# A change to a kernel

A Trainium2 kernel in Tile for eight cores. Each change is traced through the code before it is run; then its result is given, and at the end why.

## The inputs

From the reference program:

~~~python
kernel_name = 'mk_flamingo_gated_d1_seqx_r4_3920bf'
~~~

The reference program's inputs, by name, type and shape, before any split over the cores:

~~~text
x: bfloat16 [8, 100, 512]
ctx_2048: bfloat16 [8, 361, 512]
g_xattn: bfloat16 [1]
g_ffn: bfloat16 [1]
L0_xattn_Wq: bfloat16 [512, 512]
L0_xattn_bq: bfloat16 [512]
L0_xattn_Wkv: bfloat16 [512, 1024]
L0_xattn_bkv: bfloat16 [1024]
L0_xattn_Wp: bfloat16 [512, 512]
L0_xattn_bp: bfloat16 [512]
L0_ffn_Wg: bfloat16 [16, 512]
L0_ffn_W1: bfloat16 [16, 352, 512]
L0_ffn_W3: bfloat16 [16, 352, 512]
L0_ffn_W2: bfloat16 [16, 512, 352]
L0_ffn_Ws1: bfloat16 [704, 512]
L0_ffn_Ws3: bfloat16 [704, 512]
L0_ffn_Ws2: bfloat16 [512, 704]
~~~

## The kernel

This version passes the check below.

~~~python
import math
from contextlib import ExitStack
import numpy as np
import concourse.bass as bass
import concourse.tile as tile
from concourse import mybir
AF = mybir.ActivationFunctionType
ALU = mybir.AluOpType
AX = mybir.AxisListType
ET = mybir.EngineType
F32 = mybir.dt.float32
BF = mybir.dt.bfloat16
FH = mybir.dt.float16
I16 = mybir.dt.int16
ALLC = ("core_a", "core_b", "hbm")
GROUPS = [list(range(8))]
T = 100
TH = (64, 36)
NH = (512, 288)
M = 361
NK = 8 * M
NKP = 23 * 128
LN255 = math.log(255.0)
LHI = float(np.float16(LN255))
LLO = float(np.float16(LN255 - LHI))
MAGIC = 1536.0
def input_shard_spec():
    return {
        "x": (ALLC, None, None),
        "ctx_2048": (ALLC, None, None),
        "L0_ffn_W1": (ALLC, None, None),
        "L0_ffn_W3": (ALLC, None, None),
        "L0_ffn_W2": (ALLC, None, None),
        "L0_ffn_Ws1": (ALLC, None),
        "L0_ffn_Ws3": (ALLC, None),
        "L0_ffn_Ws2": (None, ALLC),
    }
class Runner:
    def __init__(self, gen, now):
        self.gen, self.ready, self.done = gen, now, False
    def run(self, now):
        while not self.done and self.ready <= now:
            try:
                self.ready = max(self.ready, now - 0.7) + next(self.gen)
            except StopIteration:
                self.done = True
    def finish(self):
        for _ in self.gen:
            pass
        self.done = True
def kernel(tc, ins, outs):
    nc = tc.nc
    ins = {k: (v if isinstance(v, bass.AP) else v[tuple(slice(None) for _ in v.shape)]) for k, v in ins.items()}
    out = outs[0][:, :, :]
    V, S, G, PE, SY = nc.vector, nc.scalar, nc.gpsimd, nc.tensor, nc.sync
    sel_np = np.zeros((8, 16, 2, 128), np.float32)
    for r in range(8):
        for e in range(2):
            sel_np[r, 2 * r + e, e, :] = 0.5
    sel_dram = nc.inline_tensor(sel_np.reshape(8, 16 * 256), "selhot")
    pid = nc.gpsimd.partition_id()
    with ExitStack() as es:
        P = es.enter_context(tc.sbuf_pool(name="persist", bufs=1))
        la_es = ExitStack()
        LA = la_es.enter_context(tc.sbuf_pool(name="loads", bufs=1))
        cin = ins["ctx_2048"].rearrange("b m c -> (b m) c")
        xin = ins["x"].rearrange("b m c -> (b m) c")
        row = lambda ap: ap.rearrange("(o n) -> o n", o=1)
        cond = LA.tile([128, 3, 512], BF, name="cond")
        SY.dma_start(out=cond[:, 0:2, :], in_=cin[0:256, :].rearrange("(t p) c -> p t c", p=128))
        nc.scalar.dma_start(out=cond[0:105, 2, :], in_=cin[256:361, :])
        xs = P.tile([T, 512], BF, name="xs")
        nc.scalar.dma_start(out=xs[:], in_=xin)
        wkv_d = ins["L0_xattn_Wkv"].rearrange("(k p) n -> p k n", p=128)
        wk = LA.tile([128, 4, 512], BF, name="wk")
        wv = LA.tile([128, 4, 512], BF, name="wv")
        wq = LA.tile([128, 4, 512], BF, name="wq")
        SY.dma_start(out=wk[:], in_=wkv_d[:, :, 0:512])
        brow = P.tile([1, 2048], BF, name="brow")
        nc.scalar.dma_start(out=brow[:, 512:1536], in_=row(ins["L0_xattn_bkv"]))
        nc.scalar.dma_start(out=brow[:, 0:512], in_=row(ins["L0_xattn_bq"]))
        SY.dma_start(out=wq[:], in_=ins["L0_xattn_Wq"].rearrange("(k p) n -> p k n", p=128))
        SY.dma_start(out=wv[:], in_=wkv_d[:, :, 512:1024])
        SY.dma_start(out=brow[:, 1536:2048], in_=row(ins["L0_xattn_bp"]))
        gt = P.tile([128, 2], BF, name="gt")
        SY.dma_start(out=gt[:, 0:1], in_=row(ins["g_xattn"]).to_broadcast((128, 1)))
        SY.dma_start(out=gt[:, 1:2], in_=row(ins["g_ffn"]).to_broadcast((128, 1)))
        wg = P.tile([16, 512], BF, name="wg")
        SY.dma_start(out=wg[:], in_=ins["L0_ffn_Wg"])
        xsb = P.tile([TH[1], 512], BF, name="xsb")
        SY.dma_start(out=xsb[:], in_=xin[TH[0]:T, :])
        wp = P.tile([64, 8, 512], BF, name="wp")
        SY.dma_start(out=wp[:], in_=ins["L0_xattn_Wp"].rearrange("(r p) n -> p r n", p=64))
        ws13n = P.tile([88, 2, 512], BF, name="ws13n")
        SY.dma_start(out=ws13n[:, 0, :], in_=ins["L0_ffn_Ws1"])
        SY.dma_start(out=ws13n[:, 1, :], in_=ins["L0_ffn_Ws3"])
        ws2n = P.tile([128, 4, 88], BF, name="ws2n")
        SY.dma_start(out=ws2n[:], in_=ins["L0_ffn_Ws2"].rearrange("(k p) i -> p k i", p=128))
        sel32 = P.tile([16, 256], F32, name="sel32")
        idf = LA.tile([128, 128], F32, name="idf")
        idb = P.tile([128, 128], BF, name="idb")
        idh = P.tile([128, 128], FH, name="idh")
        wrm = LA.tile([128, 512], BF, name="wrm")
        ones1 = P.tile([1, 512], BF, name="ones1")
        onesk = P.tile([128, 32], FH, name="onesk")
        epsn = P.tile([128, 1], F32, name="epsn")
        KVn = LA.tile([128, 3, 8, 2, 64], FH, name="KVn")
        Qn = LA.tile([T, 8, 2, 64], FH, name="Qn")
        tg = P.tile([128, 2], F32, name="tg")
        selh = P.tile([16, 2, 128], FH, name="selh")
        KT = P.tile([128, 8, M], FH, name="KT")
        VT = P.tile([64, 8, M], FH, name="VT")
        vam = P.tile([64, 8], F32, name="vam")
        vam4 = P.tile([128, 4], F32, name="vam4")
        QTs = P.tile([128, 8, T], FH, name="QTs")
        RK = P.tile([128, NKP], FH, name="RK")
        RV = P.tile([64, NKP], FH, name="RV")
        rvm = P.tile([64, 8], F32, name="rvm")
        QT = P.tile([128, 8, T], FH, name="QT")
        QA = P.tile([128, 800], FH, name="QA")
        QN = P.tile([128, 800], FH, name="QN")
        QB = P.tile([128, 64], FH, name="QB")
        Mn = [P.tile([128, 128], FH, name=f"Mn{i}") for i in range(2)]
        Ms = P.tile([64, 128], FH, name="Ms")
        W13T = P.tile([128, 2, 2, 4, 352], BF, name="W13T")
        W2T = P.tile([128, 2, 3, 512], BF, name="W2T")
        Ws13T = P.tile([128, 2, 4, 88], BF, name="Ws13T")
        Ws2T = P.tile([88, 512], BF, name="Ws2T")
        WgT = P.tile([128, 4, 16], BF, name="WgT")
        hT = [P.tile([128, 7, NH[h]], BF, name=f"hT{h}") for h in range(2)]
        cT = LA.tile([128, 4, M], BF, name="cT")
        Vn = P.tile([128, 23, 64], FH, name="Vn")
        sv = P.tile([64, 4], F32, name="sv")
        OT = [P.tile([64, NH[h]], FH, name=f"OT{h}") for h in range(2)]
        RO = [P.tile([64, 8, TH[h]], FH, name=f"RO{h}") for h in range(2)]
        x2 = [P.tile([TH[h], 512], F32, name=f"x2{h}") for h in range(2)]
        xTn = [P.tile([128, 4, TH[h]], FH, name=f"xTn{h}") for h in range(2)]
        XA = [P.tile([128, 8, 4, TH[h]], FH, name=f"XA{h}") for h in range(2)]
        wT = [P.tile([16, TH[h]], FH, name=f"wT{h}") for h in range(2)]
        WA = [P.tile([16, 8, TH[h]], FH, name=f"WA{h}") for h in range(2)]
        wB = [P.tile([128, 2, NH[h]], FH, name=f"wB{h}") for h in range(2)]
        NP = (1, 2)
        Y = [[P.tile([128, 8, 4 // NP[h], TH[h]], BF, name=f"Y{h}{p}") for p in range(NP[h])] for h in range(2)]
        A2 = [[P.tile([128, 8, 4 // NP[h], TH[h]], BF, name=f"A2{h}{p}") for p in range(NP[h])] for h in range(2)]
        x3 = [[P.tile([TH[h], 512 // NP[h]], BF, name=f"x3{h}{p}") for p in range(NP[h])] for h in range(2)]
        FN = [[P.tile([TH[h], 8, 512 // NP[h]], BF, name=f"FN{h}{p}") for p in range(NP[h])] for h in range(2)]
        def rstd(sp, mv, n):
            ve = sp.tile([128, 1], F32, tag="lnve", name="lnve")
            V.tensor_scalar(ve[0:n, :], mv, 1e-5, None, op0=ALU.add)
            rs = sp.tile([128, 1], F32, tag="lnrs", name="lnrs")
            G.tensor_tensor(rs[0:n, :], ve[0:n, :], epsn[0:n, :], op=ALU.pow)
            return rs
        with tc.sbuf_pool(name="wa", bufs=3) as wa, tc.psum_pool(name="pmm", bufs=4) as pmm, tc.psum_pool(name="ptr", bufs=3) as ptr, \
                tc.psum_pool(name="pwr", bufs=1) as po, tc.manual_schedule(engines={ET.PE, ET.Activation, ET.DVE, ET.Pool}):
            smt = lambda shape, dt, nm: ptr.tile(shape, dt, tag="tr", name=nm)
            mmt = lambda nm: pmm.tile([128, 512], F32, tag="mm", name=nm)
            warm = po.tile([128, 512], F32, tag="o", name="warm")
            def dummy(k):
                for _ in range(k):
                    PE.matmul(warm[:], wrm[:, 0:128], wrm[:], start=True, stop=True)
            V.memset(wrm[:], 0.0)
            V.memset(epsn[:], -0.5)
            G.memset(idf[:], 0.0)
            G.affine_select(out=idf[:], in_=idf[:], compare_op=ALU.not_equal, fill=1.0, base=0, pattern=[[-1, 128]], channel_multiplier=1)
            V.memset(KVn[:].rearrange("p t s h d -> p (t s h) d")[:, :, 32:64], 1.0)
            V.tensor_copy(idb[:], idf[:])
            V.tensor_copy(idh[:], idf[:])
            V.memset(ones1[:], 1.0)
            V.memset(onesk[:], 1.0)
            G.memset(Qn[:], 0.0)
            G.memset(RK[:, NK:NKP], 0.0)
            G.memset(RV[:, NK:NKP], 0.0)
            G.memset(QB[:], 0.0)
            G.dma_start(out=sel32[:], in_=sel_dram[bass.ds(pid, 1), :].rearrange("o (p f) -> (o p) f", p=16))
            dummy(9)
            for t in range(3):
                n = 128 if t < 2 else 105
                pt = smt([128, 4, 128], BF, "ptb")
                for k in range(4):
                    PE.transpose(pt[:, k, 0:n], cond[0:n, t, k * 128:(k + 1) * 128], idb[0:n, 0:n])
                S.copy(cT[:, :, t * 128:t * 128 + n], pt[:, :, 0:n])
            dummy(5)
            st = wa.tile([T, 6], F32, name="lnst")
            V.bn_stats(st[:], xs[:])
            mv = wa.tile([T, 2], F32, name="lnmv")
            V.bn_aggr(mv[:], st[:])
            rs = rstd(wa, mv[:, 1:2], T)
            xn = wa.tile([T, 512], FH, name="xn")
            V.tensor_scalar(xn[:], xs[:], mv[:, 0:1], rs[0:T, :], op0=ALU.subtract, op1=ALU.mult)
            ks_ = [128, 128, 105]
            pk = [mmt("pk")[:] for _ in range(3)]
            pq = mmt("pq")[0:T, :]
            def k_mm(t):
                n = ks_[t]
                for k in range(4):
                    PE.matmul(pk[t][0:n, :], cT[:, k, t * 128:t * 128 + n], wk[:, k, :], start=(k == 0), stop=False)
                PE.matmul(pk[t][0:n, :], ones1[:, 0:n], brow[:, 512:1024], start=False, stop=True)
            k_mm(0)
            xT = wa.tile([128, 4, T], FH, name="xT")
            pt = smt([128, 8, 128], FH, "pt")
            for k in range(4):
                PE.transpose(pt[:, k, 0:T], xn[:, k * 128:(k + 1) * 128], idh[0:T, 0:T])
            S.copy(xT[:], pt[:, 0:4, 0:T])
            k_mm(1)
            for k in range(4):
                PE.matmul(pq, xT[:, k, :], wq[:, k, :], start=(k == 0), stop=False)
            PE.matmul(pq, ones1[:, 0:T], brow[:, 0:512], start=False, stop=True)
            qf = wa.tile([T, 512], F32, name="qf")
            S.copy(qf[:], pq)
            k_mm(2)
            qa = {}
            def q_red(i, src, n):
                am = wa.tile([128, 16], F32, tag="qam", name="qam", bufs=4)
                V.tensor_reduce(am[0:n, :], src.rearrange("p (h d) -> p h d", d=32), axis=AX.X, op=ALU.max, apply_absolute_value=True)
                qa[i] = [src, n, am]
            def q_sc(i, scale):
                src, n, am = qa[i]
                sc = wa.tile([128, 16], F32, tag="qsc", name="qsc", bufs=4)
                V.tensor_scalar(sc[0:n, :], am[0:n, :], scale / 127.0, 1e-8, op0=ALU.mult, op1=ALU.max)
                iv = wa.tile([128, 16], F32, tag="qiv", name="qiv", bufs=4)
                V.reciprocal(iv[0:n, :], sc[0:n, :])
                if scale != 1.0:
                    V.tensor_scalar(iv[0:n, :], iv[0:n, :], scale, None, op0=ALU.mult)
                qa[i] = [src, n, sc, iv]
            def q_round(i, E):
                src, n, sc, iv = qa[i]
                ti = wa.tile([128, 512], I16, tag="qti", name="qti", bufs=4)
                E.tensor_tensor(ti[0:n, :].rearrange("p (h d) -> p h d", d=32), src.rearrange("p (h d) -> p h d", d=32),
                                iv[0:n, :].unsqueeze(2).to_broadcast((n, 16, 32)), op=ALU.mult)
                qa[i].append(ti)
            def q_scale(i, E, dst):
                src, n, sc, iv, ti = qa[i]
                E.tensor_tensor(dst, ti[0:n, :].rearrange("p (h d) -> p h d", d=32), sc[0:n, :].unsqueeze(2).to_broadcast((n, 16, 32)), op=ALU.mult)
            kd = lambda t: KVn[0:ks_[t], t].rearrange("p s h d -> p (s h) d")[:, :, 0:32]
            def k_tr(t):
                n = ks_[t]
                ptk = smt([128, 8, 128], FH, "ptk")
                for s in range(8):
                    PE.transpose(ptk[:, s, 0:n], KVn[0:n, t, s].rearrange("p h d -> p (h d)"), idh[0:n, 0:n])
                S.copy(KT[:, :, t * 128:t * 128 + n], ptk[:, :, 0:n])
            def v_max(j, pv):
                V.tensor_reduce(vam4[:, j:j + 1], pv[:, 0:M], axis=AX.X, op=ALU.max, apply_absolute_value=True)
            def v_mm(j):
                pv = mmt("pv")
                for k in range(4):
                    PE.matmul(pv[:, 0:M], wv[:, k, j * 128:(j + 1) * 128], cT[:, k, :], start=(k == 0), stop=False)
                PE.matmul(pv[:, 0:M], brow[:, 1024 + 128 * j:1152 + 128 * j], ones1[:, 0:M], start=False, stop=True)
                return pv
            def v_ev(j, pv):
                for hh in range(2):
                    S.copy(VT[:, 2 * j + hh, :], pv[64 * hh:64 * hh + 64, 0:M])
            RKv = RK[:, 0:NK].rearrange("p (r f) -> p r f", r=8)
            RVv = RV[:, 0:NK].rearrange("p (r f) -> p r f", r=8)
            with tc.collective(replica_groups=GROUPS, shared_outs=[RK[:], QT[:], RV[:], rvm[:]], sems=5) as cc:
                a2a = "R P S F -> S P R F"
                q_red(0, pk[0], 128)
                q_sc(0, 1.0)
                q_round(0, V)
                q_red(1, pk[1], 128)
                q_scale(0, V, kd(0))
                k_tr(0)
                q_sc(1, 1.0)
                q_red(3, qf[:], T)
                q_round(1, V)
                q_sc(3, 1.0 / math.sqrt(32.0))
                q_round(3, G)
                q_scale(1, V, kd(1))
                q_scale(3, G, Qn[:].rearrange("p s h d -> p (s h) d")[:, :, 0:32])
                pv0 = v_mm(0)
                v_ev(0, pv0)
                k_tr(1)
                cc.remote_dma_broadcast_einops(RKv[:, :, 0:256], KT[:, :, 0:256], remote_sem=cc.sems[1], rearrange=a2a)
                q_red(2, pk[2][0:105, :], 105)
                q_sc(2, 1.0)
                q_round(2, V)
                q_scale(2, V, kd(2))
                pv1 = v_mm(1)
                v_ev(1, pv1)
                ptq = smt([128, 8, 128], FH, "ptq")
                for s in range(8):
                    PE.transpose(ptq[:, s, 0:T], Qn[:, s, :, :].rearrange("p h d -> p (h d)"), idh[0:T, 0:T])
                S.copy(QTs[:], ptq[:, :, 0:T])
                cc.remote_dma_broadcast_einops(QT[:], QTs[:], remote_sem=cc.sems[0], rearrange=a2a)
                pv2 = v_mm(2)
                k_tr(2)
                cc.remote_dma_broadcast_einops(RKv[:, :, 256:361], KT[:, :, 256:361], remote_sem=cc.sems[4], rearrange=a2a)
                v_max(0, pv0)
                v_max(1, pv1)
                v_ev(2, pv2)
                v_max(2, pv2)
                pv3 = v_mm(3)
                v_ev(3, pv3)
                v_max(3, pv3)
                dummy(5)
                for hh in range(2):
                    S.copy(vam[:].rearrange("p (j h) -> p h j", h=2)[:, hh, :], vam4[64 * hh:64 * hh + 64, :])
                cc.remote_dma_broadcast_einops(RVv, VT[:], remote_sem=cc.sems[2], rearrange=a2a)
                cc.remote_dma_broadcast_einops(rvm[:].unsqueeze(2), vam[:].unsqueeze(2), remote_sem=cc.sems[3], rearrange=a2a)
                cc.wait_inc(cc.sems[0], 16, acquire=[QT[:]])
                cc.wait_inc(cc.sems[1], 16, acquire=[RK[:]])
                cc.wait_inc(cc.sems[4], 16, acquire=[RK[:]])
                cc.wait_inc(cc.sems[2], 16, acquire=[RV[:]])
                cc.wait_inc(cc.sems[3], 16, acquire=[rvm[:]])
            for mt in Mn + [Ms]:
                G.memset(mt[:], 0.0)
                for h in range(2):
                    rows = slice(0, 128) if mt is not Ms else slice(32 * h, 32 * h + 32)
                    G.memset(mt[rows, 64 * h + 34:64 * h + 35], LHI)
                    G.memset(mt[rows, 64 * h + 35:64 * h + 36], LLO)
        ps_es = ExitStack()
        pst = ps_es.enter_context(tc.psum_pool(name="pst", bufs=2))
        psm = ps_es.enter_context(tc.psum_pool(name="psm", bufs=3))
        po = ps_es.enter_context(tc.psum_pool(name="po", bufs=1))
        def small_weights(i):
            if i == 0:
                S.activation(tg[:], gt[:], AF.Tanh)
                G.tensor_copy(selh[:], sel32[:].rearrange("p (e f) -> p e f", e=2))
                return
            pw = pst.tile([128, 1024], BF, tag="st", name="pws")
            if i in (1, 2):
                wi = i - 1
                for k in range(4):
                    PE.transpose(pw[:, k * 88:(k + 1) * 88], ws13n[:, wi, k * 128:(k + 1) * 128], idb[0:88, 0:88])
                V.tensor_copy(Ws13T[:, wi], pw[:, 0:352].rearrange("p (k i) -> p k i", k=4))
            else:
                for k in range(4):
                    PE.transpose(pw[0:88, k * 128:(k + 1) * 128], ws2n[:, k, :], idb[:])
                V.tensor_scalar(Ws2T[:], pw[0:88, 0:512], 0.5, None, op0=ALU.mult)
                pw = pst.tile([128, 1024], BF, tag="st", name="pwg")
                for k in range(4):
                    PE.transpose(pw[:, k * 16:(k + 1) * 16], wg[:, k * 128:(k + 1) * 128], idb[0:16, 0:16])
                S.copy(WgT[:], pw[:, 0:64].rearrange("p (k i) -> p k i", k=4))
        la_es.close()
        tc.no_sync_barrier()
        for wi, nm in enumerate(("L0_ffn_W1", "L0_ffn_W3")):
            for e in range(2):
                SY.dma_start_transpose(out=W13T[:, wi, e], in_=ins[nm][e])
        for e in range(2):
            SY.dma_start_transpose(out=W2T[:, e, 0:2, :], in_=ins["L0_ffn_W2"][e][:, 0:256])
            SY.dma_start_transpose(out=W2T[:, e, 2:3, :], in_=ins["L0_ffn_W2"][e][:, 224:352])
        man = ExitStack()
        man.enter_context(tc.manual_schedule(engines={ET.PE, ET.Activation, ET.DVE, ET.Pool}))
        wb = es.enter_context(tc.sbuf_pool(name="wb", bufs=2))
        shared = RO + XA + WA + A2[0] + A2[1] + FN[0] + FN[1]
        gate = {}
        def c_gen(h, cc, alloc):
            n = TH[h]
            xres = xs[0:n, :] if h == 0 else xsb[:]
            sm = cc.sems[5 * h:5 * h + 3]
            cc.remote_dma_broadcast_einops(RO[h][:], OT[h][:].rearrange("p (s f) -> p s f", s=8), remote_sem=sm[0], rearrange="R P S F -> S P R F")
            cc.wait_inc(sm[0], 16, acquire=[RO[h][:]])
            yield 2.2
            py = alloc([128, 512], F32)
            for r in range(8):
                c0 = 64 * (r % 2)
                PE.matmul(py[c0:c0 + n, :], RO[h][:, r, :], wp[:, r, :], start=(r < 2), stop=(r == 7), tile_position=(0, c0))
                if r == 3:
                    yield 0.6
            PE.matmul(py[0:n, :], ones1[:, 0:n], brow[:, 1536:2048], start=False, stop=True, tile_position=(0, 0))
            yield 0.3
            yo = wb.tile([64, 512], F32, tag="yo", name="yo", bufs=1)
            S.activation(yo[0:n, :], py[64:64 + n, :], AF.Copy, scale=tg[0:n, 0:1])
            G.tensor_tensor(yo[0:n, :], yo[0:n, :], xres, op=ALU.add)
            yield 1.6
            V.scalar_tensor_tensor(x2[h][:], py[0:n, :], tg[0:n, 0:1], yo[0:n, :], op0=ALU.mult, op1=ALU.add)
            yield 0.3
            st = wb.tile([128, 6], F32, tag="st6", name="st6")
            V.bn_stats(st[0:n, :], x2[h][:])
            yield 0.3
            mv = wb.tile([128, 2], F32, tag="mv2", name="mv2")
            V.bn_aggr(mv[0:n, :], st[0:n, :])
            yield 0.2
            rs = rstd(wb, mv[0:n, 1:2], n)
            yield 1.5
            xn2 = wb.tile([128, 512], FH, tag="xn2", name="xn2")
            V.tensor_scalar(xn2[0:n, :], x2[h][:], mv[0:n, 0:1], rs[0:n, :], op0=ALU.subtract, op1=ALU.mult)
            yield 0.9
            pt = alloc([128, 4, 128], FH)
            for k in range(4):
                PE.transpose(pt[:, k, 0:n], xn2[0:n, k * 128:(k + 1) * 128], idh[0:n, 0:n])
            S.copy(xTn[h][:], pt[:, :, 0:n])
            cc.remote_dma_broadcast_einops(XA[h][:].rearrange("p r c t -> p r (c t)"), xTn[h][:].rearrange("p c t -> p (c t)"), remote_sem=sm[1], repeat="R p f -> S p R f")
            cc.wait_inc(sm[1], 16, acquire=[XA[h][:]])
            yield 1.3
            pl = alloc([128, 16], F32)[0:n, 0:16]
            for k in range(4):
                PE.matmul(pl, xTn[h][:, k, :], WgT[:, k, :], start=(k == 0), stop=(k == 3))
            yield 0.3
            t16 = lambda nm: wb.tile([128, 16], F32, tag="g" + nm, name="g" + nm)[0:n, :]
            t1 = lambda nm: wb.tile([128, 1], F32, tag="g" + nm, name="g" + nm)[0:n, :]
            t8 = lambda nm: wb.tile([128, 8], F32, tag="g" + nm, name="g" + nm)[0:n, :]
            lm = t1("lm")
            V.tensor_reduce(lm, pl, axis=AX.X, op=ALU.max, negate=True)
            gm = t8("gm")
            V.memset(gm, -1.0)
            pe, es_ = t16("pe"), t1("es")
            S.activation(pe, pl, AF.Exp, bias=lm, accum_out=es_)
            yield 0.3
            p4 = lambda ap: ap.rearrange("p (g f) -> p g f", g=4)
            V.tensor_reduce(gm[:, 0:4], p4(pe), axis=AX.X, op=ALU.max)
            yield 0.2
            g8 = t8("g8")
            V.max(g8, gm)
            yield 0.2
            gk = wb.tile([128, 4], F32, tag="ggk", name="ggk")[0:n, :]
            V.tensor_scalar(gk, gm[:, 0:4], g8[:, 1:2], None, op0=ALU.is_ge)
            er = t1("er")
            V.reciprocal(er, es_)
            yield 0.2
            mk = t16("mk")
            V.scalar_tensor_tensor(p4(mk), p4(pe), 1.0, gk.unsqueeze(2).to_broadcast((n, 4, 4)), op0=ALU.add, op1=ALU.mult)
            pn = t16("pn")
            V.tensor_scalar(pn, pe, er, None, op0=ALU.mult)
            yield 0.2
            m8 = t8("m8")
            V.max(m8, mk)
            yield 0.2
            wt = wb.tile([128, 16], FH, tag="gwt", name="gwt")[0:n, :]
            V.scalar_tensor_tensor(wt, mk, m8[:, 3:4], pn, op0=ALU.is_ge, op1=ALU.mult)
            gate[h] = wt
        def c_gate(h, cc, alloc):
            n = TH[h]
            sm = cc.sems[5 * h:5 * h + 3]
            wt = gate[h]
            pw = alloc([16, 128], FH)[0:16, 0:n]
            PE.transpose(pw, wt, idh[0:n, 0:n])
            S.copy(wT[h][:], pw)
            cc.remote_dma_broadcast_einops(WA[h][:], wT[h][:], remote_sem=sm[2], repeat="R p t -> S p R t")
            cc.wait_inc(sm[2], 16, acquire=[WA[h][:]])
            yield 1.6
            for e in range(2):
                pb = (alloc if h else alloc_b)([128, 512], F32)
                PE.matmul(pb[:, 0:NH[h]], selh[:, e, :], WA[h][:].rearrange("p r t -> p (r t)"), start=True, stop=True)
                S.copy(wB[h][:, e, :], pb[:, 0:NH[h]])
                yield 0.3
        def open_cc():
            return es.enter_context(tc.collective(replica_groups=GROUPS, shared_outs=[t[:] for t in shared], sems=12))
        def st1_gen(h, ic, alloc):
            N = NH[h]
            e, i3 = divmod(ic, 3)
            n = 88 if ic == 6 else 128
            o3 = (0, 128, 224)[i3]
            ps = []
            for wi in range(2):
                p = alloc(wi)
                for k in range(4):
                    w = Ws13T[:, wi, k, :] if ic == 6 else W13T[:, wi, e, k, o3:o3 + 128]
                    PE.matmul(p[0:n, 0:N], w, XA[h][:, :, k, :], start=(k == 0), stop=(k == 3))
                    if k % 2 == 1:
                        yield 2 * N / 1950.0
                ps.append(p)
            th = wb.tile([128, 512], FH, tag="th", name="th", bufs=3)
            S.activation(th[0:n, 0:N], ps[0][0:n, 0:N], AF.Tanh, scale=0.5)
            u = wb.tile([128, 512], F32, tag="u", name="u", bufs=3)
            V.scalar_tensor_tensor(u[0:n, 0:N], th[0:n, 0:N], 1.0, ps[0][0:n, 0:N], op0=ALU.add, op1=ALU.mult)
            if ic == 6:
                V.tensor_tensor(hT[h][0:n, ic, :], ps[1][0:n, 0:N], u[0:n, 0:N], op=ALU.mult)
                return
            hh = wb.tile([128, 512], BF, tag="hh", name="hh", bufs=4)
            V.tensor_tensor(hh[0:n, 0:N], ps[1][0:n, 0:N], u[0:n, 0:N], op=ALU.mult)
            muls.append((h, ic, hh))
        muls = []
        def mul_one():
            h, ic, hh = muls.pop(0)
            e, i3 = divmod(ic, 3)
            N = NH[h]
            for r0, r1 in ([(0, 128)] if i3 < 2 else [(32, 64), (64, 128)]):
                V.tensor_tensor(hT[h][r0:r1, ic, :], hh[r0:r1, 0:N], wB[h][r0:r1, e, :], op=ALU.mult)
        order = [6, 0, 1, 2, 3, 4, 5]
        chunks = [(c * 128, 128) for c in range(6)] + [(768, 32)]
        if True:
            mxs = {}
            stg = {}
            dq = []
            es_t = {}
            VQ = wb.tile([64, NKP], FH, name="VQ", bufs=1)
            ors = {}
            KOFF = (0, 512, 1024, 1536, 2048, 2468)
            def staged(c, g, h):
                return c == 0 or (c == 1 and g < 2) or (c < 6 and g in (2, 3) and h == c % 2)
            def sm_pe(t):
                c, g = divmod(t, 6)
                q0, nq = chunks[c]
                nk = 512 if g < 4 else 420
                ks = slice(KOFF[g], KOFF[g] + nk)
                if c < 6:
                    tl = []
                    diff = [g % 2 == 0 and staged(c, g, h) for h in range(2)]
                    if all(diff):
                        pd = pst.tile([128, 2, 512], F32, tag="st", name="pd")
                        for qq, kk, f in ((QA, ks, True), (QN, slice(KOFF[g + 1], KOFF[g + 1] + nk), False)):
                            for h in range(2):
                                PE.matmul(pd[:, h, 0:nk], qq[64 * h:64 * h + 64, q0:q0 + nq], RK[64 * h:64 * h + 64, kk],
                                          start=f, stop=not f, tile_position=(64 * h, 0))
                        return pd, nk
                    for h in range(2):
                        ps = psm.tile([128, 512], F32, tag="sm", name="psm")
                        PE.matmul(ps[0:nq, 0:nk], QA[64 * h:64 * h + 64, q0:q0 + nq], RK[64 * h:64 * h + 64, ks],
                                  start=True, stop=not diff[h], tile_position=(64 * h, 0))
                        tl.append(ps)
                    for h in range(2):
                        if diff[h]:
                            PE.matmul(tl[h][0:nq, 0:nk], QN[64 * h:64 * h + 64, q0:q0 + nq], RK[64 * h:64 * h + 64, KOFF[g + 1]:KOFF[g + 1] + nk],
                                      start=False, stop=True, tile_position=(64 * h, 0))
                else:
                    ps = psm.tile([128, 512], F32, tag="sm", name="psm")
                    PE.matmul(ps[0:64, 0:nk], QB[:], RK[:, ks], start=True, stop=True)
                    tl = [ps]
                return tl, nk
            def sm_dve(t, tl, nk, tick):
                c, g = divmod(t, 6)
                if g == 0:
                    mxs[c] = wb.tile([128, 2, 6], F32, tag="mx", name="mx")
                    V.memset(mxs[c][:], -3.0e38)
                mx = mxs[c]
                if c < 6 and g % 2 == 0 and staged(c, g, 0) and staged(c, g, 1):
                    tick()
                    tick()
                    return
                for h, ps in enumerate(tl):
                    n = 128 if c < 6 else 64
                    if not staged(c, g, h):
                        V.tensor_reduce(mx[0:n, h, g:g + 1], ps[0:n, 0:nk], axis=AX.X, op=ALU.max)
                    elif g % 2 == 1:
                        jk = wb.tile([128, 512], BF, tag="jk", name="jk")
                        V.tensor_tensor_reduce(jk[:, 0:nk], ps[:, 0:nk], stg.pop(h), 1.0, -3.0e38, op0=ALU.add, op1=ALU.max,
                                               accum_out=mx[:, h, g:g + 1])
                    tick()
            def sm_act(t, tl, nk):
                c, g = divmod(t, 6)
                if c < 6 and g % 2 == 0 and staged(c, g, 0) and staged(c, g, 1):
                    sg = wb.tile([128, 2, 512], F32, tag="sg", name="sg")
                    S.activation(sg[:, :, 0:nk], tl[:, :, 0:nk], AF.Relu)
                    for h in range(2):
                        stg[h] = sg[:, h, 0:nk]
                    return
                for h, ps in enumerate(tl):
                    if g % 2 == 0 and staged(c, g, h):
                        sg = wb.tile([128, 2, 512], F32, tag="sg", name="sg")
                        S.activation(sg[:, h, 0:nk], ps[:, 0:nk], AF.Relu)
                        stg[h] = sg[:, h, 0:nk]
            def nm_dve(c):
                mx = mxs.pop(c)
                nm = wb.tile([128, 2], F32, tag="nm", name="nm")
                if c < 6:
                    mt = Mn[c % 2]
                    hi = mt[:].rearrange("p (h f) -> p h f", h=2)
                    V.tensor_reduce(nm[:], mx[:], axis=AX.X, op=ALU.max, negate=True)
                    V.tensor_reduce(hi[:, :, 32], mx[:], axis=AX.X, op=ALU.max, negate=True)
                    dq.append(lambda: V.tensor_tensor(hi[:, :, 33], nm[:], hi[:, :, 32], op=ALU.subtract))
                else:
                    V.tensor_reduce(nm[0:64, 0:1], mx[0:64, 0, :], axis=AX.X, op=ALU.max, negate=True)
                    for h in range(2):
                        r = slice(32 * h, 32 * h + 32)
                        V.tensor_reduce(Ms[r, 64 * h + 32:64 * h + 33], mx[r, 0, :], axis=AX.X, op=ALU.max, negate=True)
                    for h in range(2):
                        r = slice(32 * h, 32 * h + 32)
                        V.tensor_tensor(Ms[r, 64 * h + 33:64 * h + 34], nm[r, 0:1], Ms[r, 64 * h + 32:64 * h + 33], op=ALU.subtract)
            def nm_pe(c):
                pm = psm.tile([128, 128], FH, tag="sm", name="pm")
                if c < 6:
                    PE.transpose(pm[:], Mn[c % 2][:], idh[:])
                else:
                    PE.transpose(pm[:, 0:64], Ms[:], idh[0:64, 0:64])
                return pm
            def nm_act(c, pm):
                q0, nq = chunks[c]
                for h in range(2):
                    o = 0 if c < 6 else 32 * h
                    S.copy(QA[64 * h + 32:64 * h + 64, q0:q0 + nq], pm[64 * h + 32:64 * h + 64, o:o + nq])
            groups = []
            for c in range(7):
                per = 512 // chunks[c][1]
                for k0 in range(0, 23, per):
                    groups.append((c, k0, min(per, 23 - k0)))
            def st_pe(i):
                c, k0, nk = groups[i]
                q0, nq = chunks[c]
                ps = pst.tile([128, 2, 512], F32, tag="st", name="st")
                for j in [*range(min(nk, KEEP)), *range(nk)]:
                    kt = k0 + j
                    for h in range(2):
                        PE.matmul(ps[:, h, j * nq:(j + 1) * nq], RK[64 * h:64 * h + 64, kt * 128:(kt + 1) * 128],
                                  QA[64 * h:64 * h + 64, q0:q0 + nq], start=True, stop=True, tile_position=(64 * h, 0))
                return ps
            def ex(i, ps):
                c, k0, nk = groups[i]
                w = nk * chunks[c][1]
                e = wb.tile([128, 2, 512], FH, tag="e", name="e", bufs=6)
                S.activation(e[:, :, 0:w], ps[:, :, 0:w], AF.Exp)
                eq = wb.tile([128, 2, 512], FH, tag="eq", name="eq", bufs=6)
                G.tensor_scalar(eq[:, :, 0:w], e[:, :, 0:w], 1.0, MAGIC, op0=ALU.mult, op1=ALU.add)
                es_t[i] = (e, eq)
            def av_pe(i):
                c, k0, nk = groups[i]
                q0, nq = chunks[c]
                if k0 == 0:
                    ors[c] = po.tile([128, 512], F32, tag="o", name="o")
                o = ors[c]
                e, eq = es_t.pop(i)
                for j in range(nk):
                    kt = k0 + j
                    n = 128 if kt < 22 else 72
                    sl = slice(j * nq, (j + 1) * nq)
                    f = dict(start=(kt == 0), stop=(kt == 22))
                    for h in range(2):
                        PE.matmul(o[64 + 32 * h:96 + 32 * h, 0:nq], onesk[0:n, :], e[0:n, h, sl], tile_position=(0, 64 + 32 * h), **f)
                    for h in range(2):
                        PE.matmul(o[32 * h:32 * h + 32, 0:nq], Vn[0:n, kt, 32 * h:32 * h + 32], eq[0:n, h, sl], tile_position=(0, 32 * h), **f)
                return c if k0 + nk == 23 else None
            def norm(c):
                q0, nq = chunks[c]
                o = ors.pop(c)
                ls = wb.tile([64, 128], F32, tag="ls", name="ls")
                S.copy(ls[:, 0:nq], o[64:128, 0:nq])
                ot = wb.tile([64, 128], F32, tag="ot", name="ot")
                S.activation(ot[:, 0:nq], o[0:64, 0:nq], AF.Identity, scale=sv[:, 0:1], bias=sv[:, 2:3])
                nb = nq // 32
                tr = wb.tile([64, 128], F32, tag="tr", name="tr")
                r4 = wb.tile([64, 4], F32, tag="r4", name="r4")
                rb = wb.tile([64, 128], F32, tag="rb", name="rb")
                h = 0 if c < 4 else 1
                def p1():
                    V.transpose(tr[:, 0:nq], ls[:, 0:nq])
                def p2():
                    V.reciprocal(r4[:, 0:nb], tr[:, 0:nq].rearrange("p (b f) -> p b f", f=32)[:, :, 0])
                def p3():
                    V.transpose(rb[:, 0:nq], r4[:, 0:nb].unsqueeze(2).to_broadcast((64, nb, 32)))
                    G.tensor_tensor(OT[h][:, q0 - 512 * h:q0 - 512 * h + nq], ot[:, 0:nq], rb[:, 0:nq], op=ALU.mult)
                if c in (3, 5, 6):
                    for p in (p1, p2, p3):
                        p()
                else:
                    dq.extend([p1, p2, p3])
            def vprep():
                va = wb.tile([64, 1], F32, name="va", bufs=1)
                V.tensor_reduce(va[:], rvm[:], axis=AX.X, op=ALU.max)
                V.tensor_scalar(sv[:, 0:1], va[:], 1.0 / 127.0, 1e-8, op0=ALU.mult, op1=ALU.max)
                vi = wb.tile([64, 1], F32, name="vi", bufs=1)
                V.reciprocal(vi[:], sv[:, 0:1])
                for g in range(3):
                    a, b = g * 1024, min(NKP, g * 1024 + 1024)
                    G.tensor_scalar(VQ[:, a:b], RV[:, a:b], vi[:], MAGIC, op0=ALU.mult, op1=ALU.add)
            def vpe(g):
                nt = 8 if g < 2 else 7
                pt = pst.tile([128, 8, 64], FH, tag="st", name="pvt")
                for j in range(nt):
                    kt = g * 8 + j
                    PE.transpose(pt[:, j, :], VQ[:, kt * 128:(kt + 1) * 128], idh[0:64, 0:64])
                S.activation(Vn[:, g * 8:g * 8 + nt, :], pt[:, 0:nt, :], AF.Copy, bias=-MAGIC)
            vs = wb.tile([64, 4], F32, name="vs", bufs=1)
            def vsum(g):
                a, b = g * 1024, min(NK, g * 1024 + 1024)
                m = (a + b) // 2
                junk = wb.tile([64, 512], FH, tag="vj", name="vj")
                V.scalar_tensor_tensor(junk[:, 0:m - a], VQ[:, a:m], 0.0, VQ[:, m:b], op0=ALU.add, op1=ALU.add, accum_out=vs[:, g:g + 1])
            def vcol():
                V.tensor_reduce(sv[:, 1:2], vs[:, 0:3], axis=AX.X, op=ALU.add)
                V.tensor_scalar(sv[:, 1:2], sv[:, 1:2], MAGIC * NK, -MAGIC, op0=ALU.subtract, op1=ALU.mult)
                V.tensor_tensor(sv[:, 2:3], sv[:, 1:2], sv[:, 0:1], op=ALU.mult)
            QAv, QNv = [a[:, 0:512].rearrange("p (r t) -> p r t", r=8) for a in (QA, QN)]
            S.mul(QNv[:, 0:2], QT[:, 0:2, 0:64], -1.0)
            V.tensor_copy(QAv[:, 0:2], QT[:, 0:2, 0:64])
            V.tensor_copy(QAv[:, 2:8], QT[:, 2:8, 0:64])
            G.tensor_scalar(QNv[:, 2:8], QT[:, 2:8, 0:64], -1.0, None, op0=ALU.mult)
            LAG = 8
            KEEP = 2
            NSM = 42
            STEP = 1.25
            ng = len(groups)
            pend_nm = None
            pend_norm = []
            avq = []
            ca = None
            def alloc_a(shape, dt):
                return psm.tile(shape, dt, tag="sm", name="ca")
            now = [0.0]
            def tick():
                if dq:
                    dq.pop(0)()
                now[0] += STEP / 2
                if ca is not None:
                    ca.run(now[0])
            moe_ics = list(order)
            def alloc_m(wi):
                return psm.tile([128, 512], F32, tag="sm", name="hm")
            t = 0
            while t < LAG + ng or avq:
                gi = t - LAG
                now[0] = t * STEP
                if t < NSM and gi % 2 == 0:
                    tl, nk = sm_pe(t)
                ps = st_pe(gi) if 0 <= gi < ng else None
                if t < NSM and gi % 2 == 1:
                    tl, nk = sm_pe(t)
                if t < NSM:
                    sm_act(t, tl, nk)
                if t < LAG:
                    if t == 0:
                        dm = po.tile([128, 512], F32, tag="o", name="dm")
                    for i in range(1):
                        PE.matmul(dm[:], RK[:, 0:128], RK[:, 0:512], start=True, stop=True)
                if t < 4:
                    small_weights(t)
                if t == 2:
                    G.tensor_copy(QA[:, 512:800].rearrange("p (r t) -> p r t", r=8), QT[:, :, 64:100])
                    G.tensor_scalar(QN[:, 512:800], QA[:, 512:800], -1.0, None, op0=ALU.mult)
                    for h in range(2):
                        G.tensor_copy(QB[64 * h:64 * h + 32, 32 * h:32 * h + 32], QA[64 * h:64 * h + 32, 768:800])
                if t == 1:
                    vprep()
                if t in (4, 5, 6):
                    vpe(t - 4)
                if t in (4, 6):
                    for g in ((0,) if t == 4 else (1, 2)):
                        vsum(g)
                if t == 10:
                    vcol()
                if pend_nm is not None:
                    pm = nm_pe(pend_nm)
                    nm_act(pend_nm, pm)
                    pend_nm = None
                for c in pend_norm:
                    norm(c)
                    if c == 3:
                        ca = Runner(c_gen(0, cc, alloc_a), now[0])
                pend_norm = []
                if t == LAG + 18:
                    cc = open_cc()
                    for h in range(2):
                        for e in range(2):
                            G.memset(hT[h][0:32, 3 * e + 2, :], 0.0)
                if ps is not None:
                    ex(gi, ps)
                if gi % 2 == 1 or gi >= ng:
                    k = 0
                    while avq and avq[0] <= gi - 2 and k < 2:
                        c = av_pe(avq.pop(0))
                        k += 1
                        if c is not None:
                            pend_norm.append(c)
                if ps is not None:
                    avq.append(gi)
                if t < NSM:
                    sm_dve(t, tl, nk, tick)
                    if t % 6 == 5:
                        nm_dve(t // 6)
                    if t % 6 == 0 and t > 0:
                        pend_nm = t // 6 - 1
                else:
                    tick()
                    tick()
                    if t == NSM:
                        pend_nm = 6
                if t == LAG + ng - 1:
                    ca.finish()
                    for _ in st1_gen(0, moe_ics.pop(0), alloc_m):
                        pass
                t += 1
            for c in pend_norm:
                norm(c)
            cg = c_gate(0, cc, alloc_a)
            next(cg)
        man.close()
        ps_es.close()
        ph = es.enter_context(tc.psum_pool(name="ph", bufs=2))
        pyp = es.enter_context(tc.psum_pool(name="pyp", bufs=2))
        pmi = es.enter_context(tc.psum_pool(name="pmi", bufs=2))
        def alloc_b(shape, dt):
            return pmi.tile(shape, dt, tag="mi", name="mi")
        def alloc_h(wi):
            return ph.tile([128, 512], F32, tag=f"h{wi}", name=f"h{wi}")
        def st2_mm(h, p, c, ics):
            N = NH[h]
            for ic in ics:
                e, i3 = divmod(ic, 3)
                n = 88 if ic == 6 else 128
                w = Ws2T[:, c * 128:(c + 1) * 128] if ic == 6 else W2T[0:n, e, i3, c * 128:(c + 1) * 128]
                PE.matmul(p[:, 0:N], w, hT[h][0:n, ic, :], start=(ic == order[0]), stop=(ic == order[-1]))
        def st2_out(h, p, c):
            N = NH[h]
            per = 4 // NP[h]
            y = Y[h][c // per]
            S.copy(y[:, :, c % per, :], p[:, 0:N].rearrange("p (s t) -> p s t", s=8))
            if c % per == per - 1:
                sem = cc.sems[5 * h + 3 + (c // per) * 2] if h else cc.sems[3]
                a = A2[h][c // per]
                cc.remote_dma_broadcast_einops(a[:].rearrange("p r c t -> p r (c t)"), y[:].rearrange("p s c t -> p s (c t)"), remote_sem=sem, rearrange="R P S F -> S P R F")
                cc.wait_inc(sem, 16, acquire=[a[:]])
        def st2(h):
            pa_, pb_ = [pyp.tile([128, 512], F32, tag="y", name="y") for _ in range(2)]
            dt = 7 * NH[h] / 1950.0
            st2_mm(h, pa_, 0, order[:-1])
            yield dt
            st2_mm(h, pb_, 1, order[:-1])
            yield dt
            st2_mm(h, pa_, 0, order[-1:])
            st2_out(h, pa_, 0)
            st2_mm(h, pb_, 1, order[-1:])
            st2_out(h, pb_, 1)
            for c in (2, 3):
                p = pyp.tile([128, 512], F32, tag="y", name="y")
                st2_mm(h, p, c, order)
                st2_out(h, p, c)
                yield dt
        def tail_gen(h):
            n = TH[h]
            ps = alloc_b([128, 512], F32)
            per = 4 // NP[h]
            x2h = x2[h]
            if h == 1:
                for _ in range(6):
                    PE.matmul(ps[:], idb[:], W2T[:, 0, 0, :], start=True, stop=True)
            for p in range(NP[h]):
                for c in range(p * per, p * per + per):
                    for r in range(8):
                        PE.matmul(ps[0:n, c * 128:(c + 1) * 128], A2[h][p][:, r, c % per, :], idb[:], start=(r == 0), stop=(r == 7))
                    if h == 0 and c == 1:
                        yield 0.5
                w = slice(p * per * 128, (p + 1) * per * 128)
                V.scalar_tensor_tensor(x3[h][p][:], ps[0:n, w], tg[0:n, 1:2], x2h[:, w], op0=ALU.mult, op1=ALU.add)
                sem = cc.sems[4] if h == 0 else cc.sems[9 + 2 * p]
                cc.remote_dma_broadcast_einops(FN[h][p][:], x3[h][p][:], remote_sem=sem, repeat="R p f -> S p R f")
                cc.wait_inc(sem, 16, acquire=[FN[h][p][:]])
                SY.dma_start(out=out[:, TH[0] * h:TH[0] * h + n, w].rearrange("b t c -> t b c"), in_=FN[h][p][:])
        for _ in cg:
            pass
        for _ in c_gen(1, cc, alloc_b):
            pass
        for _ in c_gate(1, cc, alloc_b):
            pass
        for ic in moe_ics:
            for dt in st1_gen(0, ic, alloc_h):
                pass
            while muls:
                mul_one()
        for _ in st2(0):
            pass
        es.enter_context(tc.manual_schedule(engines={ET.PE, ET.Activation, ET.DVE, ET.Pool}))
        ta = tail_gen(0)
        for i, ic in enumerate(order):
            for dt in st1_gen(1, ic, alloc_h):
                pass
            while muls:
                mul_one()
            if i >= 2:
                next(ta, None)
        for _ in ta:
            pass
        for _ in st2(1):
            pass
        for _ in tail_gen(1):
            pass
~~~

## The check

Each version is built for the chip and then run in the instruction-level simulator with its race detector on. The run must end, and the outputs must be finite and agree with the reference within bounds. A version can fail by a data race, a semaphore race, a deadlock, NaN or inf, wrong values, a read of memory that it has not written, or a refusal by the build. The simulator fills memory that was never written with NaN and refuses most reads of bytes that still belong to an earlier tile. Tile gives a tile its slot at its first write; tiles of one tag take their slots in the order in which the code first writes them, while other ready work may be reordered; a deadlock over slots is found when the kernel is built. The race detector takes semaphore waits and drains, with what follows from them, as order. Queue order serves between TensorE's matmuls and transposes, except in the row-tile case below; on another engine it does not order a compute instruction's write after an earlier compute instruction's read, whatever the distance. It also counts as data races, when nothing orders them, two engines on one PSUM bank and 32-partition quadrant, reads included; two matmuls from different row tiles of one tiling mode into one bank and quadrant; and two Pool instructions in which different Q7 cores both read or both write the same 16 partitions, the cores being counted from each operand's start partition. A wait on an engine's compute instruction covers its earlier compute instructions. Most reads of SBUF or PSUM bytes last written under another tensor's name are refused, padding included.

## Change 1, to the kernel above

~~~diff
--- before.py
+++ after.py
@@ -547,7 +547,12 @@
                     hi = mt[:].rearrange("p (h f) -> p h f", h=2)
                     V.tensor_reduce(nm[:], mx[:], axis=AX.X, op=ALU.max, negate=True)
                     V.tensor_reduce(hi[:, :, 32], mx[:], axis=AX.X, op=ALU.max, negate=True)
-                    dq.append(lambda: V.tensor_tensor(hi[:, :, 33], nm[:], hi[:, :, 32], op=ALU.subtract))
+                    dq.insert(0, lambda: V.tensor_tensor(hi[:, :, 33], nm[:], hi[:, :, 32], op=ALU.subtract))
+                    q0 = chunks[c][0]
+                    def mrow(h):
+                        for b in range(4):
+                            V.transpose(QA[64 * h + 32:64 * h + 64, q0 + 32 * b:q0 + 32 * b + 32], mt[32 * b:32 * b + 32, 64 * h + 32:64 * h + 64])
+                    dq[1:1] = [lambda: mrow(0), lambda: mrow(1)]
                 else:
                     V.tensor_reduce(nm[0:64, 0:1], mx[0:64, 0, :], axis=AX.X, op=ALU.max, negate=True)
                     for h in range(2):
@@ -745,8 +750,6 @@
                     sm_dve(t, tl, nk, tick)
                     if t % 6 == 5:
                         nm_dve(t // 6)
-                    if t % 6 == 0 and t > 0:
-                        pend_nm = t // 6 - 1
                 else:
                     tick()
                     tick()
~~~

### Trace

1. The diff, hunk by hunk.
 - Hunk 1, `nm_dve` for c < 6: the subtract that fills `hi[:, :, 33]` goes to the front of `dq` instead of its end. Two closures, `mrow(0)` and `mrow(1)`, follow it. Each issues four Vector transposes of 32×32 FP16 blocks from `Mn[c % 2]` into `QA` rows 64h+32..64h+63, columns q0..q0+127.
 - Hunk 2: `pend_nm = t // 6 - 1` goes, so `nm_pe`/`nm_act` (PE transpose into a `psm` tile, two Scalar copies) run only for chunk 6.

2. Is the index map right? Before, `pm` = `Mn` transposed, and `S.copy(QA[64 * h + 32:64 * h + 64, q0:q0 + nq], pm[64 * h + 32:64 * h + 64, o:o + nq])` put Mn[q, 64h+32+j] into QA[64h+32+j, q0+q]. Block b now reads rows 32b..32b+31, columns 64h+32..64h+63, and writes the transposed block to columns q0+32b onward. For h=1, b=3: rows 96..127, columns 96..127, into QA rows 96..127, columns q0+96..q0+127. The map is identical.

3. Are the operands legal? Input and output are FP16 in SBUF, 32 by 32, with starts on quadrant boundaries. The Trainium skill says the Vector transpose works in 32×32 blocks, which fits. The input quadrant b and output quadrant 2h+1 may differ; the hang rule concerns two SBUF inputs, and here there is one. The skill does not state a same-quadrant rule between input and output. No refusal follows from the printed lines.

4. Closures: `mt`, `hi`, `nm`, `q0` and `mrow` are locals of one `nm_dve` call, so later calls do not rebind them. `dq[1:1]` places both after the subtract, giving the order sub, mrow(0), mrow(1), then any older norm pieces.

5. First trip, c=0. `nm_dve(0)` runs at the end of t=5. At t=6, c=1 and g=0 is staged for both heads, so `tick()` runs twice: sub, mrow(0). At t=7 the first tick issues mrow(1). Chunk 0 has 23 tiles at 4 per group, so groups 0..5; `st_pe(0)` comes at t = LAG = 8. The write precedes the read.

6. Middle trip, c=2: `nm_dve(2)` at t=17; t=18 has `tl` of two tiles and two ticks (sub, mrow(0)); t=19 gives mrow(1); group 12 is at t=20. In time. The `sm_pe` reads of the same QA columns ended at t=17, in program order before the write, and Tile orders that write after those reads.

7. Last trip, c=5: `nm_dve(5)` at t=35. From t=36, `divmod(36, 6)` gives c=6, where `sm_pe` returns `tl = [ps]`. `staged(6, ...)` is false, so `for h, ps in enumerate(tl)` runs once with one tick per step. Thus t=36 issues sub, t=37 mrow(0), t=38 mrow(1). Does that beat the reader? Chunk 5 owns groups 30..35; group 30 is gi=30, t=38.

8. Within t=38, `ps = st_pe(gi) if 0 <= gi < ng else None` stands near the top, while `sm_dve(t, tl, nk, tick)` stands near the bottom. So `st_pe(30)` reads QA[64:128, 640:768] before mrow(1) is issued. `ca.run` inside tick does not pop `dq`, so nothing issues it earlier. The removed path ran at t=37 from `pend_nm` and met the deadline.

9. What does the read get? `G.tensor_copy(QA[:, 512:800]...` filled all 128 partitions at t=2 from `QT`, whose rows 96..127 come from the zeroed part of `Qn`. The bytes are written and finite. Tile sees read then write, and makes mrow(1) wait for the matmuls: no race and no cycle.

10. Effect: for the second head, queries 640..767, key tiles 0..3 (512 of 2888 keys) get exp(s) instead of 255·exp(s−max). Groups 31..35 get the shift. Numerator and denominator then mix two scales, so those 512 keys are mis-weighted by a factor exp(max)/255. This happens on every core and feeds `OT[1]`, then `x2[1]` and expert selection.

11. Remaining places. `norm(4)` extends `dq` at t=40, after mrow(1); p1..p3 go at t=40..42. `norm(2)` at t=28 is drained by t=29, before `nm_dve(4)` inserts. Chunk 6 keeps `pend_nm = 6` at t=42, used at t=43, before group 36 at t=44. `Mn` is rewritten two chunks later, after its transposes.

12. Weighing: the certain fault is chunk 5, head 1, group 30 computed with a missing shift; it is finite unless scores exceed about 11. Averaging over many keys and the tanh gate may shrink it below the bounds, which are not printed. The forecast is wrong values, with some chance that the bounds absorb it.

Verdict before the run: it gives wrong values (chance of passing: 30 in 100).

### Result

The version produced NaN or inf.

~~~text
concourse.bass_interp.WorkerFailure: Worker process crashed during simulation: 6 (exit code 1)
Worker 6 raised bass_rust.NonfiniteError: e_1918 has 1 nonfinite elements, 0.000762939453125%
~~~

## Trying a fix

Steps 7, 8 and 12 found it: `e_1918` on worker 6 holds one nonfinite element of 128·2·512, likely an unshifted score above 11.09 overflowing FP16 `exp` in group 30. Both `mrow` calls must precede `st_pe(30)`; one closure needs just two ticks.

~~~diff
--- before.py
+++ after.py
@@ -553,5 +553,5 @@
                         for b in range(4):
                             V.transpose(QA[64 * h + 32:64 * h + 64, q0 + 32 * b:q0 + 32 * b + 32], mt[32 * b:32 * b + 32, 64 * h + 32:64 * h + 64])
-                    dq[1:1] = [lambda: mrow(0), lambda: mrow(1)]
+                    dq.insert(1, lambda: (mrow(0), mrow(1)))
                 else:
                     V.tensor_reduce(nm[0:64, 0:1], mx[0:64, 0, :], axis=AX.X, op=ALU.max, negate=True)
~~~

For chunk 5 the subtract is issued at t=36 and all eight transposes at t=37, before `st_pe(30)` at t=38. Earlier chunks finish both in the step after `nm_dve`. No tile or semaphore is added, and Vector order changes little. The remaining risk is a second fault hidden behind the overflow; the index map and the other deadlines check out. Chance of passing: 88 in 100.

The patched version was refused by the build.

~~~text
(TensorTensor: I-340)Source Kernel "test_kernel:timed_kernel"File "kernel.py",line 228 [ERROR] [NCC_EBIR028] Integer TensorTensor operation mult requires matching dtypes for all operands, got in0=float32 in1=float32 out=int16 - All operands of an integer TensorTensor operation on Pool must have the same dtype. Shift operations are the exception where in1 (shift amount) must be uint32.
~~~

### A second try, on top of the first

The nonfinite message is gone, and a build refusal shows instead, likely hidden by it; the first patch touched no Pool instruction. NCC_EBIR028 names a Pool TensorTensor `mult` with two float32 inputs and an int16 output. Only `q_round(3, G)` issues that: `ti` is I16, while `qf` and `iv` are F32. The other `q_round` calls use Vector. No line of the change set it off: the line stands in the starting kernel too, whose pass these lines do not explain. `q_scale(3, G, ...)` mixes an int16 input with float32 and an FP16 output on Pool, so it likely breaks the same rule. The repair can keep the int16 rounding off Pool. Vector already performs both forms for K, so both Q calls move there.

~~~diff
--- before.py
+++ after.py
@@ -264,7 +264,7 @@
                 q_round(1, V)
                 q_sc(3, 1.0 / math.sqrt(32.0))
-                q_round(3, G)
+                q_round(3, V)
                 q_scale(1, V, kd(1))
-                q_scale(3, G, Qn[:].rearrange("p s h d -> p (s h) d")[:, :, 0:32])
+                q_scale(3, V, Qn[:].rearrange("p s h d -> p (s h) d")[:, :, 0:32])
                 pv0 = v_mm(0)
                 v_ev(0, pv0)
~~~

Vector runs the same two forms in `q_round(0, V)` and `q_scale(0, V, kd(0))`, so Q uses operations already accepted there, and no remaining Pool `tensor_tensor` has an integer operand. Tags and slot counts stay, and Tile orders the Vector write of `Qn` after its Pool memset. The risk is a further refusal on Vector's new transposes, or a different checker objection not yet shown, since the starting kernel passed with the refused form. Chance of passing: 77 in 100.

The patched version passed the check.

The run confirms that the two patches together pass, though not on a chip. They cure both faults and keep the change's aim, the Vector transposes. They give up the separate tick for each `mrow` and the Pool side of Q's quantisation. No run tested the `q_scale` move alone, and no message named that line. The first patch alone was refused by the build and gave no simulator result, so the missing nonfinite message there proved nothing; only the last run shows the overflow gone. "likely hidden by it" is wrong: each version is built before it is run in the simulator, so a nonfinite message there cannot hide a build refusal, and the starting kernel passed with the refused line. The code shows no other place to mend.

## Why change 1 failed

`e` is FP16, so an `AF.Exp` of an unshifted score above ln 65504 ≈ 11.09 overflows. A reader gets whatever the code's order has written by then: Tile orders a later write after the read and does not bring it forward. Before the change, `nm_pe` and `nm_act` wrote the shift into `QA` outside the tick queue. Only the subtract waited for a tick, and the one at t=36 issued it before the transpose at t=37.

On a chip the harm is real too: the same program order gives group 30 the wrong weights on every run, whether or not an element overflows.

The second fault's rule comes from the build message: a Pool TensorTensor counted as integer needs one dtype for all operands, except shifts. It does not come from change 1, and the printed lines do not explain why the starting kernel passed.

The trace in hindsight. Steps 7 to 10 reached the cause with correct counts, and the passing patched version bears them out. The slip is in step 12: "finite unless scores exceed about 11" named the deciding condition, then wrong values was preferred on the assumption that the scores stay below it.

The code showed how little room there was. `e = wb.tile([128, 2, 512], FH, ...)` ends at 65504, and the shift with `LHI` and `LLO` holds `e` to about 255. A missing shift removes that cap for 128 queries against 512 keys. The score range itself is not printed, so NaN or inf could be ranked first but not proved.

Step 12's idea that averaging might absorb the fault, and the 30 given to passing, were also too generous. By step 10's own factor exp(max)/255, a maximum near 11.09 weights those 512 keys about 257 times too heavily. The check also stops at a nonfinite intermediate, before any output is compared.

The build refusal could not be forecast from the change: its line is the same in the starting kernel, which passed.

To carry over. When work moves into a queue drained by ticks, count the ticks per step for each chunk, the last above all, where the loop may be shorter, against the step of the first reader. If the late value is a softmax shift feeding an FP16 `Exp`, rank overflow ahead of finite wrong values.
